# A change to a kernel

A Trainium2 kernel in raw Bass. Each change is traced through the code before it is run; then its result is given, and at the end why.

## The inputs

The reference program's inputs, by name, type and shape:

~~~text
x: float32 [1250, 768]
src: int32 [20000]
dst: int32 [20000]
edge_type_3: int32 [20000]
L0_gnn_W_fc: float32 [64, 64]
L0_gnn_attn_l: float32 [12, 64]
L0_gnn_attn_r: float32 [12, 64]
L0_gnn_W_res: float32 [64, 64]
L0_ffn_router_w: float32 [8, 768]
L0_ffn_w1: float32 [8, 768, 384]
L0_ffn_b1: float32 [8, 384]
L0_ffn_w2: float32 [8, 384, 768]
L0_ffn_b2: float32 [8, 768]
L1_gnn_W1: float32 [3, 768, 768]
L1_gnn_q1: float32 [768, 4]
L1_gnn_k1: float32 [768, 4]
L1_gnn_b1: float32 [768]
L1_gnn_W2: float32 [3, 768, 768]
L1_gnn_q2: float32 [768, 1]
L1_gnn_k2: float32 [768, 1]
L1_gnn_b2: float32 [768]
L1_ffn_g1: float32 [768]
L1_ffn_b1: float32 [768]
L1_ffn_g2: float32 [768]
L1_ffn_b2: float32 [768]
L1_ffn_Wr: float32 [768]
L1_ffn_br: float32 []
L1_ffn_Wq: float32 [768, 768]
L1_ffn_bq: float32 [768]
L1_ffn_Wk: float32 [768, 768]
L1_ffn_bk: float32 [768]
L1_ffn_Wv: float32 [768, 768]
L1_ffn_bv: float32 [768]
L1_ffn_Wo: float32 [768, 768]
L1_ffn_bo: float32 [768]
L1_ffn_Wm: float32 [768, 768]
L1_ffn_bm: float32 [768]
L1_ffn_W1: float32 [768, 384]
L1_ffn_bf1: float32 [384]
L1_ffn_W2: float32 [384, 768]
L1_ffn_bf2: float32 [768]
~~~

## The kernel

This version passes the check below. Parts that the changes do not touch are left out, as marked.

~~~python
from contextlib import ExitStack
import numpy as np
import concourse.bass as bass
from concourse import mybir
F32 = mybir.dt.float32
BF16 = mybir.dt.bfloat16
U16 = mybir.dt.uint16
I32 = mybir.dt.int32
FR = mybir.dt.float32r
ALU = mybir.AluOpType
ACT = mybir.ActivationFunctionType
AX_X = mybir.AxisListType.X
N = 1250
D = 768
E = 20000
R = 3
TP = 125
NT = N // TP
P = 128
ET = E // TP
# ... lines 21 to 24 left out
SEMAPHORES = 138
SOFTWARE_SEMAPHORES = 11
# ... lines 27 to 31 left out
class Scope:
    ROOM = 40
    def __init__(self, g, ctx):
        self.g, self.nc, self.ctx = g, g.nc, ctx
        if not g.semaphores_live and g.semaphores_used > len(g.semaphore_ids) - self.ROOM:
            g.nc.all_engine_barrier(sems_to_clear=g.semaphore_ids)
            g.semaphores_used = 0
    def sb(self, name, shape, dt=F32, side="left"):
        return self.ctx.enter_context(self.nc.sbuf_tensor(name, shape, dt, side=side))
    def ps(self, name, shape):
        return self.ctx.enter_context(self.nc.psum_tensor(name, shape, F32))
    def sem(self, name):
        handle = self.nc.alloc_semaphore(name, self.g.semaphore_ids[self.g.semaphores_used])
        self.g.semaphores_used += 1
        self.g.semaphores_live += 1
        self.ctx.callback(self.give_back, handle)
        return handle
# ... lines 49 to 53 left out
    def sems(self, name, n):
        return [self.sem(f"{name}{i}") for i in range(n)]
# ... lines 56 to 58 left out
    return bass.AP(tensor=ap.tensor, offset=offset, ap=[[0, partitions], [1, width]])
def chain(engine, sem):
    count = [0]
    def link(instruction):
        count[0] += 1
        instruction.then_inc(sem, 1)
        engine.wait_ge(sem, count[0])
# ... lines 66 to 79 left out
    def __init__(self, s):
        self.far = [s.sb(f"far{b}", [TP, N], BF16, side="right") for b in range(2)]
        self.counts = [s.sb(f"counts{i}", [TP, NT, 3 * TP], U16, side="right") for i in range(2)]
        self.far_out, self.counts_out = s.sems("far_out", 2), s.sems("counts_out", 2)
# ... lines 84 to 88 left out
def count_edges(g, x, src, dst, etype, stores):
    with ExitStack() as ctx:
        s = Scope(g, ctx)
        sb, sem = s.sb, s.sem
# ... lines 93 to 115 left out
        masks = [sb(f"masks{i}", [TP, R, N], BF16) for i in range(2)]
        sums = [s.ps(f"sums{b}", [TP, 3, 512]) for b in range(2)]
        turned = [s.ps(f"turned{b}", [TP, 512]) for b in range(2)]
# ... lines 119 to 141 left out
        def bound(engine, k, item):
            low, high = ((0, ET - 1), (4, ET + 3), (4, ET))[item]
# ... lines 144 to 360 left out
        last = pe.transpose(out[c // 3][:, (c % 3) * TP:(c % 3 + 1) * TP], rows[:, t, c * 128:(c + 1) * 128],
                            g.ident[0:TP, 0:TP])
    last.then_inc(tiled, 1)
def normalize(g, tag, src, dst, dstT, gamma=None, beta=None, eps=1e-5, beside=None, stats=None, ahead=None, stored=None):
    with ExitStack() as ctx:
# ... lines 366 to 375 left out
        rows_done, turned, copied = s.sem(f"{tag}_rows"), s.sem(f"{tag}_turned"), s.sem(f"{tag}_copied")
# ... lines 377 to 455 left out
def normalize_twice(g, x, z, n, nT, gamma, beta, keep_in, keys, eps=1e-5):
    with ExitStack() as ctx:
# ... lines 458 to 465 left out
        offset = s.sb("zn_offset", [TP, NT])
# ... lines 467 to 469 left out
        rows_done, turned, copied = s.sem("zn_rows"), s.sem("zn_turned"), s.sem("zn_copied")
# ... lines 471 to 531 left out
        last = dve.bn_stats(g.row_stats[:, t, i, :], rows[:, t, i * 384:(i + 1) * 384])
    return last
def project_gat(g, hT, w_fc, w_res, attn_l, attn_r, ft, res, ks, qd):
    H, DH = 12, 64
    with ExitStack() as ctx:
# ... lines 537 to 577 left out
        def _(pool):
            pool.memset(pair[:, :, :], 0.0).then_inc(zeroed, 1)
            pool.memset(score_w[:, :, :, :], 0.0).then_inc(zeroed, 1)
            pool.memset(ft[:, :, :, DH:DH + 1], 1.0).then_inc(zeroed, 1)
        @block.vector
        def _(dve):
# ... lines 584 to 592 left out
            for k in range(2):
                for lr in range(2):
                    first = lr * H + k
# ... lines 596 to 598 left out
            for i in range(MORE):
# ... lines 600 to 603 left out
                dve.tensor_tensor(g.far_u[:, n, :], g.far_u[:, n, :], mask[:, 2, :], op=ALU.min).then_inc(merged, 1)
            for t in range(NT):
# ... lines 606 to 613 left out
                dve.tensor_copy(qd[:, t, :], score_ps[t % 2][0:TP, H:2 * H]).then_inc(rest_out, 1)
# ... lines 615 to 617 left out
        def _(pe):
            pe.wait_ge(w_in, 96)
            for i in range(2):
                pe.transpose(out_ps[0][:, i, 0:DH], w2[:, i, :], g.ident[0:DH, 0:DH])
            pe.transpose(out_ps[0][0:DH, 2, 0:2 * H], attn[:, :], g.ident[0:2 * H, 0:2 * H]).then_inc(w_turned, 1)
# ... lines 623 to 638 left out
        def _(act):
            for t in range(NT):
                act.wait_ge(made, t + 1)
                act.activation(res[:, t, :].rearrange("p (c e) -> p c e", c=KC), chunks[t % 2][:, :, 1, :], ACT.Copy)
                act.activation(ft[:, t, :, 0:DH].rearrange("p (c k) e -> p c k e", k=2),
                               chunks[t % 2][:, :, 0, :].rearrange("p c (k e) -> p c k e", k=2),
# ... lines 645 to 651 stand in the diff
    RB = len(row)
    MB = 4
    with ExitStack() as ctx:
        s = Scope(g, ctx)
        least_all = s.sb(f"{tag}_least", [P, CH])
        least = least_all[0:TP, :]
        most = s.sb(f"{tag}_most", [TP, NT, CH])
        leaky = s.sb(f"{tag}_leaky", [TP, NT, CH])
        top = s.sb(f"{tag}_top", [TP, NT, heads])
        scoresT = s.sb(f"{tag}_rowsT", [2 * CH if score_of else CH, N])
        rowsT = scoresT[0:CH, :]
        low = s.sb(f"{tag}_low", [CH, 1])
        junk = junk or [s.sb(f"{tag}_junk{i}", [TP, N])[:, :] for i in range(2)]
        mask = [s.sb(f"{tag}_mask{i}", [P, N], BF16) for i in range(MB)] if mask_of else None
        turn_ps = s.ps(f"{tag}_turn", [2 * CH if score_of else CH, 3, 512])
        score_ps = s.ps(f"{tag}_score_ps", [TP, 512]) if score_of else None
        tile, weights = score_of or (None, None)
        in_parts = bool(score_of) and len(tile(0, 0, 1)) == 2
        STEP = TP + 1 if in_parts else TP
        weight_parts = [s.sb(f"{tag}_score_w{j}", [128, KC, 2 * CH], FR) for j in range(2)] if in_parts else None
        scored, scores_out, weights_split = s.sem(f"{tag}_scored"), s.sem(f"{tag}_scores_out"), s.sem(f"{tag}_w_split")
        turned, copied, low_done = s.sem(f"{tag}_turned"), s.sem(f"{tag}_copied"), s.sem(f"{tag}_low_done")
        out_done, low_out, least_in = s.sem(f"{tag}_rows_out"), s.sem(f"{tag}_low_out"), s.sem(f"{tag}_least_in")
        row_in, mask_in = s.sems(f"{tag}_row_in", RB), s.sems(f"{tag}_mask_in", MB)
        junked, v_chain, low_scaled = s.sem(f"{tag}_junked"), s.sem(f"{tag}_vc"), s.sem(f"{tag}_low_scaled")
# ... lines 677 to 686 left out
        def keep_shifted(act):
            act.wait_ge(out_done, 16)
            act.wait_ge(low_done, 1)
# ... lines 690 to 698 left out
        def _(pe):
            if score_of:
                if in_parts:
                    pe.wait_ge(weights_split, 2)
                for j, (t0, t1) in enumerate(groups):
                    out = turn_ps[:, j, 0:(t1 - t0) * STEP]
                    for c in range(KC):
                        if in_parts:
                            last = three(pe, out, [x[:, c, :] for x in weight_parts], tile(c, t0, t1),
                                         c == 0, c == KC - 1)
                        else:
                            last = pe.matmul(out, weights[:, c, :, :, :].rearrange("p i r h -> p (i r h)"),
                                             tile(c, t0, t1)[0], start=(c == 0), stop=(c == KC - 1))
                last.then_inc(turned, 1)
                pe.wait_ge(copied, 3)
                for t in range(NT):
                    last = pe.transpose(score_ps[:, t * 2 * CH:(t + 1) * 2 * CH], scoresT[:, t * TP:(t + 1) * TP],
                                        g.ident[0:2 * CH, 0:2 * CH])
                last.then_inc(scored, 1)
            else:
                for t in range(NT):
                    last = pe.transpose(turn_ps[:, t // 4, (t % 4) * TP:(t % 4 + 1) * TP], ks[:, t, :],
                                        g.ident[0:TP, 0:TP])
# ... lines 722 to 727 stand in the diff
                other.pool(pool)
        @block.scalar
        def _(act):
            if other:
                other.load(act)
            act.wait_ge(turned, 1)
            for j, (t0, t1) in enumerate(groups):
                act.activation(scoresT[:, t0 * TP:t1 * TP].rearrange("p (a b) -> p a b", b=TP),
                               turn_ps[:, j, 0:(t1 - t0) * STEP].rearrange("p (a b) -> p a b", b=STEP)[:, :, 0:TP],
                               ACT.Copy).then_inc(copied, 1)
            if score_of:
                act.wait_ge(scores_out, 1)
            act.activation(ks_low[:, :, :], ks[:, :, :], ACT.Copy, scale=0.2).then_inc(low_scaled, 1)
# ... lines 741 to 746 stand in the diff
                if m >= MB:
                    sp.wait_ge(junked, (m - MB + 1) * group)
                sp.dma_start(mask[m % MB][:, :], mask_of(m // NT, m % NT)).then_inc(mask_in[m % MB], 16)
            def load_rows(n):
                if n >= RB:
                    sp.wait_ge(junked, (n - RB + 1) * NT * group)
                src = bass.AP(tensor=g.rows_dram.tensor, offset=n * group * N, ap=[[0, P], [N, group], [1, N]])
                sp.dma_start(row[n % RB], src).then_inc(row_in[n % RB], 16)
# ... lines 755 to 757 left out
            if early:
                early.load(sp)
            sp.wait_ge(copied, 3)
            sp.dma_start(g.rows_dram[0:CH, :], rowsT).then_inc(out_done, 16)
            sp.wait_ge(out_done, 16)
            for n in range(RB - 1):
                load_rows(n)
            sp.wait_ge(low_done, 1)
            sp.dma_start(g.low_dram[0:CH, :], low[:, :]).then_inc(low_out, 16)
            sp.wait_ge(low_out, 16)
            sp.dma_start(least_all[:, :], rows_of(g.low_dram, P, 0, CH)).then_inc(least_in, 16)
            for n in range(NG):
                for t in range(NT if mask else 0):
                    if n * NT + t + MB < NG * NT:
                        load_masks(n * NT + t + MB)
                    if t == 0 and n + RB - 1 < NG:
# ... lines 774 to 779 stand in the diff
                sp.wait_ge(shift_out, 16)
        @block.vector
        def _(dve):
            link = chain(dve, v_chain)
            if in_parts:
                flat = weights[:, :, :, :, :].rearrange("p c i r h -> p c (i r h)")
                dve.tensor_copy(weight_parts[0][:, :, :], flat).then_inc(weights_split, 1)
                dve.wait_ge(weights_split, 1)
                dve.tensor_tensor(weight_parts[1][:, :, :], flat, weight_parts[0][:, :, :].bitcast(F32),
                                  op=ALU.subtract).then_inc(weights_split, 1)
            dve.wait_ge(copied, 3)
            dve.tensor_reduce(out=low[:, :], in_=rowsT, op=ALU.min, axis=AX_X).then_inc(low_done, 1)
            if score_of:
                dve.wait_ge(scored, 1)
# ... lines 794 to 800 stand in the diff
                    if mask:
                        dve.wait_ge(mask_in[m % MB], m // MB * 16 + 16)
                    for k in range(group):
                        i = m * group + k
                        c = n * group + k
                        if i >= 2:
                            dve.wait_ge(junked, i - 1)
                        far = mask[m % MB][0:TP, :] if mask else g.far_u[:, t, :]
                        dve.tensor_tensor_reduce(out=junk[i % 2], in0=row[n % RB][0:TP, k, :], in1=far,
                                                 scale=1.0, scalar=3 * FAR, op0=ALU.subtract, op1=ALU.max,
# ... lines 811 to 821 stand in the diff
                                       op=ALU.max))
            for r in range(rels):
                at = slice(r * heads, (r + 1) * heads)
                link(dve.tensor_tensor(shifted[:, :, 0, at], qd[:, :, at], top[:, :, :], op=ALU.subtract))
                link(dve.scalar_tensor_tensor(out=shifted[:, :, 1, at], in0=qd[:, :, at], scalar=0.2,
                                              in1=top[:, :, :], op0=ALU.mult, op1=ALU.subtract))
            dve.nop().then_inc(shift_ready, 1)
class RelationWeights:
    def __init__(self, s, g, layers, weights):
        self.g, self.layers, self.weights = g, layers, weights
        self.qk = [s.sb(f"relw_qk{n}", [128, KC, 2, q.shape[1]]) for n, (w, q, k) in enumerate(layers)]
        self.chunk = [s.sb(f"relw_chunk{i}", [128, D]) for i in range(2)]
        self.wT = [s.sb(f"relw_wT{i}", [128, KC, 128]) for i in range(2)]
        self.turn_ps = [s.ps(f"relw_turn{i}", [128, 2, 512]) for i in range(2)]
        self.out_ps = s.ps("relw_out", [128, 512])
        self.qk_in, self.chunk_in = s.sem("relw_qk_in"), s.sems("relw_chunk_in", 2)
        self.turned, self.copied, self.made = s.sem("relw_turned"), s.sem("relw_copied"), s.sem("relw_made")
        self.taken = s.sem("relw_taken")
        self.steps = [(n, r, c) for n in range(len(layers)) for r in range(R) for c in range(KC)]
    def load_chunk(self, act, i):
        n, r, c = self.steps[i]
        act.dma_start(self.chunk[i % 2][:, :], self.layers[n][0][r, c * 128:(c + 1) * 128, :]
# ... lines 844 to 853 left out
    def tensor(self, pe):
        pe.wait_ge(self.qk_in, 32 * len(self.layers))
        for i in range(len(self.steps) + 1):
            if i < len(self.steps):
                pe.wait_ge(self.chunk_in[i % 2], i // 2 * 16 + 16)
                if i >= 2:
                    pe.wait_ge(self.copied, i - 1)
                for f in range(KC):
                    last = pe.transpose(self.turn_ps[i % 2][:, f // 3, (f % 3) * 128:(f % 3 + 1) * 128],
                                        self.chunk[i % 2][:, f * 128:(f + 1) * 128], self.g.ident[:, :])
                last.then_inc(self.turned, 1)
            if i >= 1:
                n, r, c = self.steps[i - 1]
                H2 = 2 * self.weights[n].shape[4]
                at = (r * KC + c) * H2
                if n >= 1 and r == 0 and c == 0:
                    pe.wait_ge(self.taken, n)
                pe.wait_ge(self.copied, i)
                for f in range(KC):
                    last = pe.matmul(self.out_ps[:, at:at + H2], self.wT[(i - 1) % 2][:, f, :],
                                     self.qk[n][:, f, :, :].rearrange("p i h -> p (i h)"),
                                     start=(f == 0), stop=(f == KC - 1))
                last.then_inc(self.made, 1)
    def scalar(self, act):
        for i in range(len(self.steps)):
            act.wait_ge(self.turned, i + 1)
# ... lines 880 to 883 left out
            act.activation(self.wT[i % 2][:, :, :].rearrange("p (a b) d -> p a (b d)", a=2),
                           self.turn_ps[i % 2][:, :, 0:384], ACT.Copy).then_inc(self.copied, 1)
            if (i + 1) % (R * KC) == 0:
                n = i // (R * KC)
                H = self.weights[n].shape[4]
# ... lines 889 to 896 left out
class RelationValues:
    def __init__(self, s, g, tag, hT, w, b, bias):
        self.g, self.hT, self.w, self.b, self.bias = g, hT, w, b, bias
        self.bias_in, self.ends_set = s.sem(f"{tag}_bias_in"), s.sem(f"{tag}_ends_set")
        self.w_sb = [s.sb(f"{tag}_w{i}", [128, KC, D]) for i in range(2)]
        self.stage = [s.sb(f"{tag}_stage{i}", [P, D]) for i in range(3)]
        self.out_ps = [s.ps(f"{tag}_out{i}", [TP, 2, 512]) for i in range(2)]
        self.w_in, self.made, self.out = s.sems(f"{tag}_w_in", 2), s.sem(f"{tag}_made"), s.sem(f"{tag}_taken")
        self.sent = s.sems(f"{tag}_sent", 3)
# ... lines 906 to 917 left out
    def tensor(self, pe):
        for n in range(R * NT):
            r, t = divmod(n, NT)
            if t == 0:
                pe.wait_ge(self.w_in[r % 2], r // 2 * 16 + 16)
            if n >= 2:
                pe.wait_ge(self.out, n - 1)
            if n == R * NT - 4:
                self.turn_late(pe)
            for a in range(2):
                for c in range(KC):
                    last = pe.matmul(self.out_ps[n % 2][:, a, 0:384], self.hT[:, c, t * TP:(t + 1) * TP],
                                     self.w_sb[r % 2][:, c, a * 384:(a + 1) * 384], start=(c == 0), stop=(c == KC - 1))
            last.then_inc(self.made, 1)
# ... lines 932 to 955 left out
class WideRelationValues:
    HALF = D // 2
    def __init__(self, s, g, tag, parts, w, b, bias, stage):
        self.g, self.parts, self.w, self.b, self.bias, self.stage = g, parts, w, b, bias, stage
        self.raw = [s.sb(f"{tag}_raw{i}", [128, KC, self.HALF]) for i in range(2)]
        self.w_parts = [[s.sb(f"{tag}_w{i}{j}", [128, KC, self.HALF], FR) for j in range(2)] for i in range(2)]
        self.out_ps = [s.ps(f"{tag}_out{i}", [TP, 512]) for i in range(4)]
        self.bias_in, self.bias_added = s.sem(f"{tag}_bias_in"), s.sem(f"{tag}_bias_added")
        self.raw_in, self.high, self.low = s.sems(f"{tag}_raw_in", 2), s.sem(f"{tag}_high"), s.sem(f"{tag}_low")
        self.made, self.out = s.sem(f"{tag}_made"), s.sem(f"{tag}_out_taken")
        self.sent, self.ends_set = s.sems(f"{tag}_sent", 4), s.sem(f"{tag}_ends_set")
        self.halves = [(r, a) for r in range(R) for a in range(2)]
# ... lines 968 to 989 left out
    def tensor(self, pe):
        for n in range(len(self.halves) * NT):
            k, t = divmod(n, NT)
            if t == 0:
                pe.wait_ge(self.high, k + 1)
                pe.wait_ge(self.low, k + 1)
            if n >= 4:
                pe.wait_ge(self.out, n - 3)
            if n == len(self.halves) * NT - 8:
                self.turn_late(pe)
            for c in range(KC):
                last = three(pe, self.out_ps[n % 4][:, 0:self.HALF], [x[:, c, t, 0:TP] for x in self.parts],
                             [x[:, c, :] for x in self.w_parts[k % 2]], c == 0, c == KC - 1)
            last.then_inc(self.made, 1)
# ... lines 1004 to 1039 left out
class EarlyCounts:
    def __init__(self, s, g, tag):
        self.g = g
        self.tiles = [s.sb(f"{tag}_counts{i}", [P, KEYS], U16) for i in range(2)]
        self.loaded = s.sems(f"{tag}_counts_in", 2)
# ... lines 1045 to 1048 left out
def attend(g, tag, heads, width, ks, ks_low, shifted, finish, h_out, early):
    CH = ks.shape[2]
    rels = CH // heads
    BANKS, PAIRS, HALF = 8, NT // 2, NT // 2
# ... lines 1053 to 1055 left out
    with ExitStack() as ctx:
        s = Scope(g, ctx)
        rows_all = [s.sb(f"{tag}_rows{i}", [P, rels, 2, N]) for i in range(2)]
        rows = [x[0:TP, :, :, :] for x in rows_all]
        high = [s.sb(f"{tag}_high{i}", [TP, N]) for i in range(5)]
        lowb = [s.sb(f"{tag}_lowb{i}", [TP, N]) for i in range(3)]
# ... lines 1062 to 1068 left out
        acc = s.ps(f"{tag}_acc", [TP, BANKS, 512])
        rows_in = [s.sems(f"{tag}_rows_in{i}", rels) for i in range(2)]
        exp_done, max_done, wts_done, wts_used = (s.sem(f"{tag}_{n}") for n in ("exp", "max", "wts", "wts_used"))
# ... lines 1072 to 1086 left out
        def _(pe):
            pe.wait_ge(ones, VB)
            for i, (h, t, r) in enumerate(steps):
                first, final = i % per_head == 0, i % per_head == per_head - 1
# ... lines 1091 to 1100 left out
        def _(act):
# ... lines 1102 to 1106 left out
            for i, (h, t, r) in enumerate(steps):
# ... lines 1108 to 1117 left out
                act.activation(lowb[i % LB][:, :], rows[h % 2][:, r, 1, :], ACT.Exp,
                               bias=ks_low[:, t, c:c + 1]).then_inc(exp_done, 1)
# ... lines 1120 to 1122 left out
        def _(dve):
# ... lines 1124 to 1149 left out
            def larger(i):
                dve.wait_ge(exp_done, i + 1)
                dve.tensor_tensor(high[i % HB][:, :], high[i % HB][:, :], lowb[i % LB][:, :],
                                  op=ALU.max).then_inc(max_done, 1)
            larger(0)
            for i, (h, t, r) in enumerate(steps):
# ... lines 1156 to 1160 left out
                dve.wait_ge(max_done, i + 1)
                dve.scalar_tensor_tensor(out=wts[i % HB][:, :], in0=high[i % HB][:, :], scalar=1.0,
                                         in1=counts_of(i), op0=ALU.min, op1=ALU.mult).then_inc(wts_done, 1)
# ... lines 1164 to 1174 left out
        def _(sp):
            def load_rows(h, r):
                src = bass.AP(tensor=g.shift_dram.tensor, offset=(r * heads + h) * N, ap=[[0, P], [CH * N, 2], [1, N]])
                sp.dma_start(rows_all[h % 2][:, r, :, :], src).then_inc(rows_in[h % 2][r], 16)
            def load_counts(n):
                if n >= CB:
                    sp.wait_ge(wts_done, (n - CB + 1) * rels)
# ... lines 1182 to 1190 left out
            load_rows(0, 0)
            load_values(0)
            for r in range(1, rels):
                load_rows(0, r)
                load_values(r)
            for i, (h, t, r) in enumerate(steps):
# ... lines 1197 to 1202 left out
                    load_counts(n + CB - 1)
                if i % per_head >= 6 and i % per_head < 6 + rels and h + 1 < heads:
                    if h:
                        sp.wait_ge(exp_done, h * per_head)
                    load_rows(h + 1, i % per_head - 6)
        @block.gpsimd
# ... lines 1209 to 1215 stand in the diff
    pieces = [(0, 512), (512, 1024), (1024, N)]
    steps = [(h, t) for h in range(H) for t in range(NT)]
    COPY, TURN, TAKE = 3, 5, 7
# ... lines 1219 to 1230 stand in the diff
        shares = s.sb(f"{tag}_shares", [TP, NT, DV])
# ... lines 1232 to 1239 stand in the diff
        zeroed, cleared = s.sem(f"{tag}_zeroed"), s.sem(f"{tag}_cleared")
        fills = ([g.sorted_dram[k * P:(k + 1) * P, :] for k in range(SLOT_TILES + 2)]
                 + [g.slot_dram[k * P:(k + 1) * P, :] for k in range(2 * N // P, SLOT_TILES)])
        block = s.block()
        wts = high
        @block.tensor
        def _(pe):
            for t in range(NT):
                last = pe.transpose(acc[1][0:2 * H, t // 4, (t % 4) * TP:(t % 4 + 1) * TP],
                                    shifted[:, t, :, :].rearrange("p a c -> p (a c)"), g.ident[0:TP, 0:TP])
            last.then_inc(turned, 1)
            pe.wait_ge(copied, 2)
            def turn_sums(h):
                pe.wait_ge(sums_out, h + 1)
                if h >= 1:
                    pe.wait_ge(taken, h)
                for d in range(NT):
                    last = pe.transpose(back[:, d // HALF, (d % HALF) * WIDTH:(d % HALF + 1) * WIDTH],
# ... lines 1258 to 1263 stand in the diff
                for b, (c0, c1) in enumerate(pieces):
                    last = pe.matmul(acc[h % 2][0:WIDTH, b, 0:c1 - c0], ft[:, t, h, :], wts[i % HB][:, c0:c1],
                                     start=(t == 0), stop=(t == NT - 1))
                last.then_inc(multiplied, 1)
                if t == TURN and h >= 1:
                    turn_sums(h - 1)
# ... lines 1270 to 1279 stand in the diff
                    act.wait_ge(sums_turned, h)
# ... lines 1281 to 1286 stand in the diff
                    act.wait_ge(multiplied, i - HB + 1)
                if i >= LB:
                    act.wait_ge(max_done, i - LB + 1)
                act.activation(high[i % HB], rows[h % 2][:, 0, :], ACT.Exp, bias=ks[:, t, h:h + 1])
                act.activation(lowb[i % LB], rows[h % 2][:, 1, :], ACT.Exp,
                               bias=ks_low[:, t, h:h + 1]).then_inc(exp_done, 1)
# ... lines 1293 to 1296 left out
        def _(dve):
            link = chain(dve, v_chain)
            def larger(i):
                dve.wait_ge(exp_done, i + 1)
                dve.tensor_tensor(high[i % HB], high[i % HB], lowb[i % LB],
                                  op=ALU.max).then_inc(max_done, 1)
            def take_out(h):
# ... lines 1304 to 1308 left out
                link(dve.tensor_tensor(shares[:, :, :].rearrange("p (a d) w -> p a d w", a=2), by_tile[:, :, :, 0:DV],
                                       recip[:, :].rearrange("p (a d) -> p a d", a=2).unsqueeze(3)
                                       .to_broadcast([TP, 2, HALF, DV]), op=ALU.mult))
                at = slice(h * DV, (h + 1) * DV)
                dve.tensor_tensor(res[:, :, at], res[:, :, at], shares[:, :, :], op=ALU.add).then_inc(taken, 1)
            larger(0)
            for i, (h, t) in enumerate(steps):
                if i + 1 < len(steps):
                    larger(i + 1)
                dve.wait_ge(max_done, i + 1)
                dve.scalar_tensor_tensor(out=wts[i % HB], in0=high[i % HB], scalar=1.0,
                                         in1=g.counts_u[:, t, :], op0=ALU.min, op1=ALU.mult).then_inc(wts_done, 1)
                if t == TAKE and h >= 1:
                    take_out(h - 1)
            take_out(H - 1)
            dve.wait_ge(taken, H)
        @block.sync
        def _(sp):
# ... lines 1327 to 1338 stand in the diff
            sp.wait_ge(cleared, 16 * len(fills))
        @block.gpsimd
        def _(pool):
            pool.memset(zeros[:, :], 0.0).then_inc(zeroed, 1)
def attend_wide(g, tag, ks, ks_low, shifted, room, finish):
    CH = ks.shape[2]
    SPAN = 4
    units = [(d, min(d + SPAN, NT)) for d in range(0, NT, SPAN)]
    W = SPAN * TP
    COLS = D + 2
    pieces = [(0, 512), (512, COLS)]
    steps = [(u, r, t) for u in range(len(units)) for t in range(NT) for r in range(CH)]
    per_unit = NT * CH
    with ExitStack() as ctx:
        s = Scope(g, ctx)
        flat = room[:, :, :].rearrange("p t d -> p (t d)")
        rows_all = [flat[:, i * 2 * CH * W:(i + 1) * 2 * CH * W].rearrange("p (r i w) -> p r i w", r=CH, i=2)
                    for i in range(2)]
        rows = [x[0:TP, :, :, :] for x in rows_all]
        high = [s.sb(f"{tag}_high{i}", [TP, W]) for i in range(4)]
        lowb = [s.sb(f"{tag}_lowb{i}", [TP, W]) for i in range(3)]
        HB, LB, PB = len(high), len(lowb), 3
        wts = high
# ... lines 1362 to 1368 left out
        acc = s.ps(f"{tag}_acc", [TP, SPAN, 2, 512])
        rows_in, counts_in, value_in = s.sems(f"{tag}_rows_in", 2), s.sems(f"{tag}_counts_in", NT), s.sems(f"{tag}_value_in", 3)
        exp_done, max_done, wts_done = s.sem(f"{tag}_exp"), s.sem(f"{tag}_max"), s.sem(f"{tag}_wts_done")
# ... lines 1372 to 1388 left out
        def _(pe):
            for i, (u, r, t) in enumerate(steps):
                d0, d1 = units[u]
                first, final = i % per_unit == 0, i % per_unit == per_unit - 1
# ... lines 1393 to 1402 left out
        def _(act):
            act.wait_ge(ends, 3)
            def weigh(i):
# ... lines 1406 to 1414 left out
                act.activation(lowb[i % LB][:, 0:w], rows[u % 2][:, r, 1, 0:w], ACT.Exp,
                               bias=ks_low[:, t, r:r + 1]).then_inc(exp_done, 1)
# ... lines 1417 to 1429 left out
        def _(dve):
# ... lines 1431 to 1446 left out
            def weigh(i):
# ... lines 1448 to 1451 left out
                dve.tensor_tensor(high[i % HB][:, 0:w], high[i % HB][:, 0:w], lowb[i % LB][:, 0:w],
                                  op=ALU.max).then_inc(max_done, 1)
                dve.wait_ge(max_done, i + 1)
# ... lines 1455 to 1457 left out
                dve.scalar_tensor_tensor(out=wts[i % HB][:, 0:w], in0=high[i % HB][:, 0:w], scalar=1.0,
                                         in1=by_relation, op0=ALU.min, op1=ALU.mult).then_inc(wts_done, 1)
            weigh(0)
            for i, (u, r, t) in enumerate(steps):
# ... lines 1462 to 1465 left out
                dve.tensor_tensor(value_parts[i % PB][1][:, :], values[i % 3][:, :],
                                  value_parts[i % PB][0][:, :].bitcast(F32), op=ALU.subtract).then_inc(value_low, 1)
                dve.wait_ge(wts_high, i + 1)
                dve.tensor_tensor(parts_of(wts_parts[i % PB][1], w), by_tile(wts[i % HB], w),
                                  parts_of(wts_parts[i % PB][0], w).bitcast(F32), op=ALU.subtract).then_inc(wts_low, 1)
# ... lines 1471 to 1475 left out
        def _(sp):
            def load_rows(u):
                d0, d1 = units[u]
                w = (d1 - d0) * TP
                for r in range(CH):
                    src = bass.AP(tensor=g.shift_dram.tensor, offset=r * N + d0 * TP, ap=[[0, P], [CH * N, 2], [1, w]])
                    sp.dma_start(rows_all[u % 2][:, r, :, 0:w], src).then_inc(rows_in[u % 2], 16)
            load_rows(0)
            for i, (u, r, t) in enumerate(steps):
# ... lines 1485 to 1491 left out
                if i % per_unit == 4 and u >= 1 and u + 1 < len(units):
                    sp.wait_ge(exp_done, u * per_unit)
# ... lines 1494 to 1499 left out
def gat_layer(g, x, src, dst, etype, w_fc, w_res, attn_l, attn_r, layers, weights):
    nc = g.nc
    H, DH = 12, 64
    stored = ExitStack()
    stores = CountStores(Scope(g, stored))
    count_edges(g, x, src, dst, etype, stores)
    with ExitStack() as ctx:
        s = Scope(g, ctx)
        ks = s.sb("gat_ks", [TP, NT, H])
        qd = s.sb("gat_qd", [TP, NT, H])
        ks_low = s.sb("gat_ks_low", [TP, NT, H])
        shifted = s.sb("gat_shifted", [TP, NT, 2, H])
        res = s.sb("gat_res", [TP, NT, D])
        with ExitStack() as inner:
            si = Scope(g, inner)
            ft = si.sb("gat_ft", [TP, NT, H, DH + 1])
            with ExitStack() as inmost:
                hT = Scope(g, inmost).sb("gat_hT", [128, KC, N])
# ... lines 1518 to 1529 stand in the diff
        def _(dve):
            for t in range(NT):
                dve.scalar_tensor_tensor(out=g.x[:, t, :], in0=res[:, t, :], scalar=0.0, in1=g.x[:, t, :],
                                         op0=ALU.max, op1=ALU.add).then_inc(added, 1)
            dve.wait_ge(added, NT)
def scratch(g):
# ... lines 1536 to 1538 left out
    g.rows_dram = nc.dram_tensor("rows_dram", (24, N), F32).ap()
    g.shift_dram = nc.dram_tensor("shift_dram", (24, N), F32).ap()
# ... lines 1541 to 1547 left out
class ExpertWeights:
    def __init__(self, s, w1, w2):
        X, rows, F = w1.shape
        self.size = rows // 128 * F
        self.sources = (w1, w2)
        self.raw = [s.sb(f"moe_raw{n}", [128, self.size]) for n in range(2)]
        self.parts = [[s.sb(f"moe_w{n}{j}", [128, 2 * self.size], FR) for j in range(2)] for n in range(2)]
        self.zeros = s.sb("moe_zeros", [128, self.size])
# ... lines 1556 to 1561 left out
    def split(self, pool, n, e, high_done, high_count, ready):
        high, low = self.parts_of(n, e)
        pool.tensor_tensor(high, self.raw[n][:, :], self.zeros[:, :], op=ALU.add).then_inc(high_done, 1)
        pool.wait_ge(high_done, high_count)
        pool.tensor_tensor(low, self.raw[n][:, :], high.bitcast(F32), op=ALU.subtract).then_inc(ready, 1)
class RouterLogits:
    def __init__(self, s, g, hT, router_w, logit_ps, expert_weights, first_in):
        X = router_w.shape[0]
        self.g, self.hT, self.router_w, self.logit_ps, self.X = g, hT, router_w, logit_ps, X
        self.expert_weights, self.first_in = expert_weights, first_in
        self.rw = s.sb("logit_w", [X, D])
        self.rwT = s.sb("logit_wT", [128, KC, X])
        self.rows = s.sb("logit_rows", [X, N])
        self.row_ps = s.ps("logit_row", [X, 3, 512])
        self.w_in, self.w_turned, self.w_copied = s.sem("logit_w_in"), s.sem("logit_w_turned"), s.sem("logit_w_copied")
        self.high, self.low = s.sem("logit_high"), s.sem("logit_low")
        self.rows_made, self.rows_out, self.made = s.sem("logit_rows_made"), s.sem("logit_rows_out"), s.sem("logit_made")
# ... lines 1579 to 1586 left out
    def make_high(self, act, t):
        for n in range(2):
            if t == 4 * n + 4:
                if n == 0:
                    act.wait_ge(self.first_in, 32)
                act.activation(self.expert_weights.parts_of(n, 0)[0], self.expert_weights.raw[n][:, :],
                               ACT.Copy).then_inc(self.high, 1)
    def make_low(self, dve):
        for n in range(2):
            dve.wait_ge(self.high, n + 1)
            high, low = self.expert_weights.parts_of(n, 0)
# ... lines 1598 to 1607 left out
    def tensor(self, pe, t, copied):
        for k, (a, b) in enumerate(TOKENS):
            if t != (b - 1) // TP:
                continue
            if k == 0:
                pe.wait_ge(self.w_copied, 1)
            pe.wait_ge(copied, 2 * (t + 1))
            for c in range(KC):
                last = pe.matmul(self.row_ps[:, k, 0:b - a], self.rwT[:, c, :], self.hT[:, c, a:b],
                                 start=(c == 0), stop=(c == KC - 1))
            last.then_inc(self.rows_made, 1)
# ... lines 1619 to 1630 left out
def route(g, logit_ps, X, gate, rank, expert_weights):
    with ExitStack() as ctx:
# ... lines 1633 to 1636 left out
        before = s.sb("route_before", [TP, X, X])
        top = s.sb("route_top", [TP, NT])
        v_chain, before_done, shifted, exp_done = s.sem("route_vc"), s.sem("route_before_done"), s.sem("route_shifted"), s.sem("route_exp")
# ... lines 1640 to 1678 left out
    pe.matmul(out, still[0], moving[0], start=first, stop=False)
    pe.matmul(out, still[0], moving[1], start=False, stop=False)
    return pe.matmul(out, still[1], moving[0], start=False, stop=final)
SLOT_TILES = -(-2 * N // P) + 8
def assign_slots(g, h, rank, gate, x_experts, slots, gates, b2, gateT, table_i):
    X = x_experts
    with ExitStack() as ctx:
# ... lines 1686 to 1690 left out
        total = s.sb("slot_total", [TP, NT + 1, X])
# ... lines 1692 to 1699 left out
        after = s.sb("slot_after", [1, X - 1, SLOT_TILES])
# ... lines 1701 to 1801 left out
def experts(g, b1, expert_weights, table):
    X, F = b1.shape
    FC = F // 128
    with ExitStack() as ctx:
# ... lines 1806 to 1808 left out
        rows = [s.sb(f"moe_rows{u}", [P, D]) for u in range(2)]
        rowsT = [[s.sb(f"moe_rowsT{u}{j}", [128, KC, P], FR) for j in range(2)] for u in range(2)]
# ... lines 1811 to 1813 left out
        turn_ps = s.ps("moe_turn", [128, 2, 512])
# ... lines 1815 to 1818 left out
        rows_in, turned, high_out, low_out = s.sems("moe_rows_in", 2), s.sem("moe_turned"), s.sem("moe_high_out"), s.sem("moe_low_out")
# ... lines 1820 to 1954 left out
        def _(act):
            def load_rows(i, u):
                act.dma_start(rows[u][:, :], g.sorted_dram[bass.ds((i * 2 + u) * P, P), :]).then_inc(rows_in[u], 16)
# ... lines 1958 to 1989 left out
def combine(g, slots, gates):
    with ExitStack() as ctx:
        s = Scope(g, ctx)
        rows = [s.sb(f"comb_rows{i}", [TP, D]) for i in range(6)]
        stats_done = s.sem("comb_stats")
        rows_in, added = [s.software_sem(f"comb_rows_in{i}") for i in range(6)], s.sem("comb_added")
# ... lines 1996 to 2019 left out
def moe_layer(g, router_w, w1, b1, w2, b2):
    X = router_w.shape[0]
    with ExitStack() as ctx:
# ... lines 2023 to 2026 left out
        with ExitStack() as both:
            expert_weights = ExpertWeights(Scope(g, both), w1, w2)
            with ExitStack() as inner:
                si = Scope(g, inner)
# ... lines 2031 to 2044 left out
    return bass.AP(tensor=g.far_dram.tensor, offset=r * N + t * TP * R * N, ap=[[R * N, P], [1, N]])
# ... lines 2046 to 2049 left out
        turned, copied, low_out, ends_set = (s.sem(f"parts_{x}") for x in ("turned", "copied", "low_out", "ends_set"))
# ... lines 2051 to 2080 left out
def rgat_layers(g, w1, b1, w2, b2, weights):
    with ExitStack() as ctx:
# ... lines 2083 to 2085 left out
        for layer, (tag, w) in enumerate((("rg1", w1), ("rg2", w2))):
            H = weights[layer].shape[4]
# ... lines 2088 to 2128 left out
QT = PICKED // 2
HEADS = 12
DH = D // HEADS
class KeyWeights:
    def __init__(self, s, wk, w_sb):
        self.wk, self.w_sb, self.w_in = wk, w_sb, s.sem("pick_wk_in")
# ... lines 2135 to 2143 left out
        junk = free[:, 4 * N + D:4 * N + 3 * D].rearrange("p (a d) -> p a d", a=2)
# ... lines 2145 to 2151 left out
        total = s.sb("pick_total", [TP, 1])
        ps = s.ps("pick_ps", [128, 512])
        turn_ps = [s.ps(f"pick_turn{i}", [QT, 512]) for i in range(2)]
# ... lines 2155 to 2160 left out
        small_in, ready, scored, turned, score_out, srow_in = (
            s.sem(f"pick_{x}") for x in ("small_in", "ready", "scored", "turned", "score_out", "srow_in"))
        weighed, ranked, v_chain, dots, copied = (
            s.sem(f"pick_{x}") for x in ("weighed", "ranked", "vc", "dots", "copied"))
# ... lines 2165 to 2295 left out
        weights = {"mix": 0, "value": 1, "query": 2}
# ... lines 2297 to 2362 left out
        total = s.sb("att_total", [QT, len(units)])
# ... lines 2364 to 2370 left out
        turn_ps = s.ps("att_turn", [TP, 512])
# ... lines 2372 to 2374 left out
        scored, topped, exp_done, scaled, turned, turned_out = (
            s.sem(f"att_{x}") for x in ("scored", "topped", "exp", "scaled", "turned", "turned_out"))
# ... lines 2377 to 2511 left out
class FeedWeights:
    def __init__(self, s, g, w1, b1, w2, b2):
        self.g, self.sources = g, (w1, b1, w2, b2)
        F = w1.shape[1]
        self.up_w = s.sb("ff_up_w", [128, KC, F])
        self.down_w = s.sb("ff_down_w", [128, F // 128, D])
        self.b1_cols = s.sb("ff_b1", [128, F // 128])
        self.b2_row = s.sb("ff_b2", [1, D])
        self.up_in, self.down_in, self.x_in = s.sem("ff_up_in"), s.sem("ff_down_in"), s.sem("ff_x_in")
# ... lines 2521 to 2602 left out
            keep = sa.sb("keep", [TP, NT])
# ... lines 2604 to 2633 left out
    total = SEMAPHORES + SOFTWARE_SEMAPHORES
    first = min(i for i in free if all(k in free for k in range(i, i + total)))
# ... lines 2636 to 2639 left out
        g.ident = s.sb("ident", [128, 128])
# ... lines 2641 to 2650 left out
            g.far_u = sf.sb("far_u", [TP, NT, N], BF16)
# ... lines 2652 to 2671 left out
~~~

## The check

Each version is built for the chip and then run in the instruction-level simulator with its race detector on. The run must end, and the outputs must be finite and agree with the reference within bounds. A version can fail by a data race, a semaphore race, a deadlock, NaN or inf, wrong values, a read of memory that it has not written, or a refusal by the build. The simulator fills memory that was never written with NaN and refuses most reads of bytes that still belong to an earlier tile.

## Change 1, to the kernel above

~~~diff
--- before.py
+++ after.py
@@ -645,7 +645,7 @@
                                ACT.Copy).then_inc(values_out, 1)
             act.wait_ge(values_out, NT)
 def greatest(g, tag, heads, group, row, mask_of, ks, qd, ks_low, shifted, score_of=None, beside=None,
-             junk=None, early=None):
+             junk=None, early=None, heads_first=None):
     CH = ks.shape[2]
     rels = CH // heads
     NG = CH // group
@@ -722,6 +722,9 @@
                 last.then_inc(turned, 1)
             if other:
                 other.tensor(pe)
+            if heads_first:
+                pe.wait_ge(copied, 3)
+                heads_first.tensor(pe, turn_ps)
         if other:
             @block.gpsimd
             def _(pool):
@@ -741,6 +744,11 @@
             if other:
                 other.scalar(act)
             act.wait_ge(low_scaled, 1)
+            if heads_first:
+                act.wait_ge(out_done, 16)
+                act.wait_ge(low_done, 1)
+                heads_first.keep(act, turn_ps, rowsT)
+                heads_first.exponentials(act, junked, CH * NT)
         @block.sync
         def _(sp):
             def load_masks(m):
@@ -774,6 +782,8 @@
                         load_rows(n + RB - 1)
                 if not mask and n + RB - 1 < NG:
                     load_rows(n + RB - 1)
+            if heads_first:
+                heads_first.load_rows(sp, rowsT)
             if score_of:
                 sp.wait_ge(shift_copied, 3)
                 sp.dma_start(g.shift_dram[0:2 * CH, :], scoresT[:, :]).then_inc(shift_out, 16)
@@ -794,7 +804,23 @@
                 parts = score_ps[:, 0:NT * 2 * CH].rearrange("p (t i c) -> p t i c", i=2, c=CH)
                 dve.tensor_copy(qd[:, :, :], parts[:, :, 1, :])
                 dve.tensor_copy(ks[:, :, :], parts[:, :, 0, :]).then_inc(scores_out, 1)
+            def bounded(a, b):
+                all_tiles = least[:, a:b].unsqueeze(1).to_broadcast([TP, NT, b - a])
+                link(dve.tensor_tensor(most[:, :, a:b], most[:, :, a:b], all_tiles, op=ALU.max))
+                link(dve.tensor_tensor(most[:, :, a:b], most[:, :, a:b], qd[:, :, a:b], op=ALU.add))
+                link(dve.scalar_tensor_tensor(out=leaky[:, :, a:b], in0=most[:, :, a:b], scalar=0.2,
+                                              in1=most[:, :, a:b], op0=ALU.mult, op1=ALU.max))
+            first = heads_first.HEADS if heads_first else 0
             for n in range(NG):
+                if first and n == first:
+                    dve.wait_ge(junked, first * NT)
+                    dve.wait_ge(least_in, 16)
+                    bounded(0, first)
+                    dve.tensor_tensor(heads_first.shifted[:, :, 0, :], qd[:, :, 0:first], leaky[:, :, 0:first],
+                                      op=ALU.subtract)
+                    link(dve.scalar_tensor_tensor(out=heads_first.shifted[:, :, 1, :], in0=qd[:, :, 0:first], scalar=0.2,
+                                                  in1=leaky[:, :, 0:first], op0=ALU.mult, op1=ALU.subtract))
+                    dve.nop().then_inc(heads_first.ready, 1)
                 dve.wait_ge(row_in[n % RB], n // RB * 16 + 16)
                 for t in range(NT):
                     m = n * NT + t
@@ -811,11 +837,7 @@
                                                  accum_out=most[:, t, c:c + 1]).then_inc(junked, 1)
             dve.wait_ge(junked, CH * NT)
             dve.wait_ge(least_in, 16)
-            all_tiles = least[:, :].unsqueeze(1).to_broadcast([TP, NT, CH])
-            link(dve.tensor_tensor(most[:, :, :], most[:, :, :], all_tiles, op=ALU.max))
-            link(dve.tensor_tensor(most[:, :, :], most[:, :, :], qd[:, :, :], op=ALU.add))
-            link(dve.scalar_tensor_tensor(out=leaky[:, :, :], in0=most[:, :, :], scalar=0.2, in1=most[:, :, :],
-                                          op0=ALU.mult, op1=ALU.max))
+            bounded(first, CH)
             link(dve.tensor_copy(top[:, :, :], leaky[:, :, 0:heads]))
             for r in range(1, rels):
                 link(dve.tensor_tensor(top[:, :, :], top[:, :, :], leaky[:, :, r * heads:(r + 1) * heads],
@@ -1209,7 +1231,48 @@
         def _(pool):
             for i in range(VB):
                 pool.memset(stream[i][:, width:width + 1], 1.0).then_inc(ones, 1)
-def attend_narrow(g, tag, ks, ks_low, shifted, ft, res):
+class EarlyHeads:
+    HEADS, STEPS = 2, 2
+    def __init__(self, s, g, tag, ks, ks_low):
+        self.g, self.ks, self.ks_low = g, ks, ks_low
+        G = self.HEADS
+        self.rows_all = [s.sb(f"{tag}_rows{i}", [P, 2, N]) for i in range(G)]
+        self.lowb_all = [s.sb(f"{tag}_lowb{i}", [P, N]) for i in range(self.STEPS)]
+        self.shifted = s.sb(f"{tag}_early_shifted", [TP, NT, 2, G])
+        masks = g.far_u[:, :, :].rearrange("p t n -> p (t n)").bitcast(F32)
+        self.high = [masks[:, i * N:(i + 1) * N] for i in range(NT // 2)]
+        self.rows_in, self.exp_done = s.sems(f"{tag}_rows_in", G), s.sem(f"{tag}_exp")
+        self.ready, self.turned = s.sem(f"{tag}_early_ready"), s.sem(f"{tag}_early_turned")
+        self.copied, self.out = s.sem(f"{tag}_early_copied"), s.sem(f"{tag}_early_out")
+    def tensor(self, pe, turn_ps):
+        G = self.HEADS
+        pe.wait_ge(self.ready, 1)
+        for t in range(NT):
+            last = pe.transpose(turn_ps[0:2 * G, t // 4, (t % 4) * TP:(t % 4 + 1) * TP],
+                                self.shifted[:, t, :, :].rearrange("p a c -> p (a c)"), self.g.ident[0:TP, 0:TP])
+        last.then_inc(self.turned, 1)
+    def keep(self, act, turn_ps, rowsT):
+        act.wait_ge(self.turned, 1)
+        for j, (t0, t1) in enumerate(((0, 4), (4, 8), (8, NT))):
+            act.activation(rowsT[0:2 * self.HEADS, t0 * TP:t1 * TP], turn_ps[0:2 * self.HEADS, j, 0:(t1 - t0) * TP],
+                           ACT.Copy).then_inc(self.copied, 1)
+    def exponentials(self, act, junked, total):
+        for t in range(self.STEPS):
+            act.wait_ge(junked, total - NT + 2 * t + 2)
+            if t == 0:
+                act.wait_ge(self.rows_in[0], 16)
+            act.activation(self.high[t], self.rows_all[0][0:TP, 0, :], ACT.Exp, bias=self.ks[:, t, 0:1])
+            act.activation(self.lowb_all[t][0:TP, :], self.rows_all[0][0:TP, 1, :], ACT.Exp,
+                           bias=self.ks_low[:, t, 0:1]).then_inc(self.exp_done, 1)
+    def load_rows(self, sp, rowsT):
+        G, shift_dram = self.HEADS, self.g.shift_dram
+        sp.wait_ge(self.copied, 3)
+        sp.dma_start(shift_dram[0:2 * G, :], rowsT[0:2 * G, :]).then_inc(self.out, 16)
+        sp.wait_ge(self.out, 16)
+        for h in range(G):
+            src = bass.AP(tensor=shift_dram.tensor, offset=h * N, ap=[[0, P], [G * N, 2], [1, N]])
+            sp.dma_start(self.rows_all[h][:, :, :], src).then_inc(self.rows_in[h], 16)
+def attend_narrow(g, tag, ks, ks_low, shifted, ft, res, early):
     H = ks.shape[2]
     WIDTH = ft.shape[3]
     DV = WIDTH - 1
@@ -1219,12 +1282,11 @@
     HALF = NT // 2
     with ExitStack() as ctx:
         s = Scope(g, ctx)
-        rows_all = [s.sb(f"{tag}_rows{i}", [P, 2, N]) for i in range(2)]
+        rows_all = early.rows_all
         rows = [x[0:TP, :, :] for x in rows_all]
-        shiftedT = rows[1][0:2 * H, 0, :]
-        masks = g.far_u[:, :, :].rearrange("p t n -> p (t n)").bitcast(F32)
-        high = [masks[:, i * N:(i + 1) * N] for i in range(NT // 2)]
-        lowb = [s.sb(f"{tag}_lowb{i}", [TP, N])[:, :] for i in range(4)]
+        shiftedT = s.sb(f"{tag}_shiftedT", [2 * H, N])[:, :]
+        high = early.high
+        lowb = [x[0:TP, :] for x in early.lowb_all] + [s.sb(f"{tag}_lowb{i}", [TP, N])[:, :] for i in range(early.STEPS, 4)]
         HB, LB = len(high), len(lowb)
         sumsT = s.sb(f"{tag}_sumsT", [WIDTH, N])
         recip = s.sb(f"{tag}_recip", [TP, NT])
@@ -1232,8 +1294,8 @@
         acc = [s.ps(f"{tag}_acc{i}", [128, 3, 512]) for i in range(2)]
         back = s.ps(f"{tag}_back", [TP, 2, 512])
         turned, copied, rows_out = s.sem(f"{tag}_turned"), s.sem(f"{tag}_copied"), s.sem(f"{tag}_rows_out")
-        rows_in = s.sems(f"{tag}_rows_in", 2)
-        exp_done, max_done, wts_done = s.sem(f"{tag}_exp"), s.sem(f"{tag}_max"), s.sem(f"{tag}_wts_done")
+        rows_in = early.rows_in
+        exp_done, max_done, wts_done = early.exp_done, s.sem(f"{tag}_max"), s.sem(f"{tag}_wts_done")
         multiplied, sums_out, sums_turned = s.sem(f"{tag}_multiplied"), s.sem(f"{tag}_sums_out"), s.sem(f"{tag}_sums_turned")
         taken, v_chain = s.sem(f"{tag}_taken"), s.sem(f"{tag}_vc")
         zeros = s.sb(f"{tag}_zeros", [P, D])
@@ -1258,6 +1320,8 @@
                                         sumsT[:, d * TP:(d + 1) * TP], g.ident[0:WIDTH, 0:WIDTH])
                 last.then_inc(sums_turned, 1)
             for i, (h, t) in enumerate(steps):
+                if t == 0 and h == 1:
+                    pe.wait_ge(copied, 2)
                 if t == 0 and h >= 2:
                     pe.wait_ge(sums_out, h - 1)
                 pe.wait_ge(wts_done, i + 1)
@@ -1270,10 +1334,11 @@
             turn_sums(H - 1)
         @block.scalar
         def _(act):
-            act.wait_ge(turned, 1)
-            act.activation(shiftedT[:, 0:8 * TP].rearrange("p (a b) -> p a b", a=2), acc[1][0:2 * H, 0:2, 0:4 * TP],
-                           ACT.Copy).then_inc(copied, 1)
-            act.activation(shiftedT[:, 8 * TP:N], acc[1][0:2 * H, 2, 0:2 * TP], ACT.Copy).then_inc(copied, 1)
+            def copy_shifted():
+                act.wait_ge(turned, 1)
+                act.activation(shiftedT[:, 0:8 * TP].rearrange("p (a b) -> p a b", a=2), acc[1][0:2 * H, 0:2, 0:4 * TP],
+                               ACT.Copy).then_inc(copied, 1)
+                act.activation(shiftedT[:, 8 * TP:N], acc[1][0:2 * H, 2, 0:2 * TP], ACT.Copy).then_inc(copied, 1)
             def copy_sums(h):
                 act.wait_ge(multiplied, (h + 1) * NT)
                 if h >= 1:
@@ -1281,6 +1346,10 @@
                 act.activation(sumsT[:, :], acc[h % 2][0:WIDTH, :, :].rearrange("p a b -> p (a b)")[:, 0:N],
                                ACT.Copy).then_inc(sums_out, 1)
             for i, (h, t) in enumerate(steps):
+                if i < early.STEPS:
+                    continue
+                if i == early.STEPS + 4:
+                    copy_shifted()
                 if t == 0:
                     act.wait_ge(rows_in[h % 2], h // 2 * 16 + 16)
                 if i >= HB:
@@ -1327,12 +1396,11 @@
             sp.wait_ge(copied, 2)
             sp.dma_start(g.rows_dram[0:2 * H, :], shiftedT).then_inc(rows_out, 16)
             sp.wait_ge(rows_out, 16)
-            for h in range(H):
-                if h >= 2:
-                    sp.wait_ge(exp_done, (h - 1) * NT)
+            for h in range(early.HEADS, H):
+                sp.wait_ge(exp_done, (h - 1) * NT)
                 src = bass.AP(tensor=g.rows_dram.tensor, offset=h * N, ap=[[0, P], [H * N, 2], [1, N]])
                 sp.dma_start(rows_all[h % 2][:, :, :], src).then_inc(rows_in[h % 2], 16)
-                if h == 1:
+                if h == 2:
                     sp.wait_ge(zeroed, 1)
                     for fill in fills:
                         sp.dma_start(fill, zeros[:, :]).then_inc(cleared, 16)
@@ -1518,12 +1586,13 @@
                 normalize(g, "gat_ln", g.x, res, hT, stats=g.row_stats, stored=stores)
                 stored.close()
                 project_gat(g, hT, w_fc, w_res, attn_l, attn_r, ft, res, ks, qd)
+            early = EarlyHeads(si, g, "gat2", ks, ks_low)
             with ExitStack() as inmost:
                 sm = Scope(g, inmost)
-                row = [sm.sb(f"gat_row{i}", [P, 1, N])[:, :, :] for i in range(3)]
+                row = [x[:, :].unsqueeze(1) for x in early.lowb_all] + [sm.sb("gat_row2", [P, 1, N])[:, :, :]]
                 greatest(g, "gat", H, 1, row, None, ks, qd, ks_low, shifted,
-                         beside=lambda sc: RelationWeights(sc, g, layers, weights))
-            attend_narrow(g, "gat2", ks, ks_low, shifted, ft, res)
+                         beside=lambda sc: RelationWeights(sc, g, layers, weights), heads_first=early)
+            attend_narrow(g, "gat2", ks, ks_low, shifted, ft, res, early)
         added = s.sem("gat_added")
         block = s.block()
         @block.vector
~~~

### Trace

1. Hunks in diff order.
 - `greatest` gains `heads_first=None`.
 - PE: after `other.tensor(pe)`, waits `copied` 3, then `heads_first.tensor` writes `turn_ps[0:4, ...]`.
 - ACT: after `low_scaled`, waits `out_done` and `low_done`, then `keep` (turn_ps to rowsT) and `exponentials` (into `high[t]`, `lowb_all[t]`).
 - SP: `heads_first.load_rows` goes through `shift_dram` to `rows_all`.
 - DVE: `bounded(a, b)` replaces three whole-width ops; at n == 2 it makes `heads_first.shifted` and increments `ready`.
 - Class `EarlyHeads`: rows_all 2 x [128,2,1250], lowb_all 2 x [128,1250], shifted, `high` over `g.far_u`, 7 semaphores.
 - `attend_narrow`: takes rows, high, lowb, `rows_in` and `exp_done` from `early`; `shiftedT` becomes its own [24,1250] buffer.
 - PE: a new `pe.wait_ge(copied, 2)` at h == 1, t == 0.
 - ACT: the copies into `shiftedT` become `copy_shifted()`, called at `i == early.STEPS + 4`; steps 0 and 1 are skipped.
 - SP: row loads start at h = 2; the fills are issued at h == 2.
 - `gat_layer`: creates `early`, and `row` reuses `lowb_all`.

2. Early `bounded`. H = 12, group = 1, so NG = 12, CH = 12, rels = 1. At n == 2 DVE has waited `junked` 20, so columns 0 and 1 of `most` are finished. `least_in` needs only `low_done`, which came before the loop. `leaky[:, :, 0:2]` equals `top` there, because rels is 1. The first `shifted` write has no increment, but the linked one behind it on the same in-order queue is waited for before `dve.nop().then_inc(heads_first.ready, 1)`. The Trainium skill says a nop increment alone is no completion signal; the link's wait stands before it, so it closes. At the end `bounded(2, 12)` covers the other columns.

3. PE and `turn_ps`. Are the old contents still being read? `pe.wait_ge(copied, 3)` follows ACT's three reads. The outputs are [4,125] in banks 0 to 2, and the operand is [125,4] against `ident[0:TP, 0:TP]`. ACT reads after `self.turned` 1. No bank is shared at one time, so this closes.

4. `keep` overwrites `rowsT[0:4]`. Its readers are the DMA to rows_dram (`out_done` 16) and the minimum (`low_done` 1); ACT waits for both. SP then waits early `copied` 3, stores 4 rows, waits `out` 16, and reads rows h and h + 2 by `[G * N, 2]`, G = 2. That matches the (a c) order. Closes.

5. `exponentials` against the row buffers and far_u. Rows n use `row[n % 3]`: n = 9 uses lowb_all[0], n = 10 uses lowb_all[1], n = 11 uses row2. The waits are `junked` 120 - 10 + 2 = 112 and 114, above the 110 that ends n = 10. `high[0]` covers far_u tiles 0 and 1, last read at increments 111 and 112; `high[1]` covers tiles 2 and 3, at 113 and 114. Closes exactly. `rows_in[0]` 16 comes from SP, whose last `load_rows(11)` needs `junked` 90; no cycle there.

6. Semaphores held across `greatest`. `early` keeps 7 live, so no clear can fall at the scopes inside. Would the 138 ids run out? The number used before `project_gat` depends on left-out lines, so no total can be formed. The same holds for SBUF: during `greatest` about 20,160 bytes are added per partition, but `counts_u` and other residents are in left-out lines. Neither gives a finding.

7. Counters entering `attend_narrow`. `exp_done` stands at 2 once the early work is done; `larger(0)` and `larger(1)` wait for 1 and 2. The first step ACT issues is i = 2, raising it to 3. SP's wait for h = 2 is `exp_done` 10, the end of head 0. `rows_in[1]` is awaited by ACT at h = 1 for 16, and at h = 2 `rows_in[0]` for 32. Counts agree.

8. PE start of `attend_narrow`. The unchanged lines read: `last.then_inc(turned, 1)` and, directly after, `pe.wait_ge(copied, 2)`, before `turn_sums` and the step loop. Does a hunk remove that wait? The hunk at 1232 ends with `zeros`, old line 1239; counting on through `zeroed, cleared`, the two lines of `fills`, `block`, `wts` and the PE body puts the wait at 1251. The next hunk starts at 1258, on the continuation line with `sumsT`. Both hunks have the same new-minus-old offset, 62, so nothing between them changed. The wait stays, and the new one at h == 1 is in addition to it.

9. ACT by hand, HB = len(high) = 5, LB = 4.
 - i = 0, 1: `continue`.
 - i = 2, 3: no wait shown in force; writes high[2], high[3] and lowb[2], lowb[3]; `exp_done` reaches 4.
 - i = 4: `i >= LB`, waits `max_done` 1, met by DVE's `larger(0)`; `exp_done` becomes 5.
 - i = 5: `i == early.STEPS + 4` is 5 == 6, false. `if i >= HB` holds, so ACT waits `multiplied` 5 - 5 + 1 = 1.
 - i = 6: would call `copy_shifted()`, the only place that increments this `copied`.

10. Can `multiplied` reach 1 otherwise? Its increment, `last.then_inc(multiplied, 1)`, is in PE's step loop, behind the wait of step 8. PE waits for `copied` 2, which ACT gives only at i = 6; ACT at i = 5 waits for `multiplied` 1, which PE gives only after `copied` 2. Before the change, ACT copied at its very start, so the wait was harmless. DVE can make weights 0 to 4, but they do not raise `multiplied`. SP is also held at `sp.wait_ge(copied, 2)`. The cycle is closed on every schedule.

11. Remaining places. `shiftedT` in its own buffer no longer overlaps rows[1], so loaded head 1 survives. The added wait at h == 1 would guard `acc[1]` until its copy has ended. Lowb slots 0 and 1 are sliced to [TP, N] and agree in shape with slots 2 and 3.

12. Weighing: the early path in `greatest` orders its accesses. Space and semaphore ids rest on unseen lines. The certain fault is the retained `pe.wait_ge(copied, 2)` against a `copy_shifted()` delayed past ACT's first `multiplied` wait. The forecast is a hang in `attend_narrow`, with PE, ACT and SP waiting for ever.

Verdict before the run: it deadlocks (chance of passing: 3 in 100).

### Result

The version deadlocked.

~~~text
DeadlockException: Deadlock detected!
simulate(): machine quiescent with 17 timeline(s) still parked — deadlock:
  core 0 I-5804: parked on SemWait { wait: SyncWait { sync_type: semaphore, id: 197, ant_name: Some("gat2_copied"), wait_mode: sem_ge_imm, wait_value: Some(2), wait_reg: None }, receive_overhead_ns: 12 }
  core 0 I-6448: parked on SemWait { wait: SyncWait { sync_type: semaphore, id: 201, ant_name: Some("gat2_multiplied"), wait_mode: sem_ge_imm, wait_value: Some(1), wait_reg: None }, receive_overhead_ns: 4 }
  core 0 I-6977: parked on SemWait { wait: SyncWait { sync_type: semaphore, id: 161, ant_name: Some("gat2_exp"), wait_mode: sem_ge_imm, wait_value: Some(6), wait_reg: None }, receive_overhead_ns: 7 }
[cut]
~~~

## Trying a fix

Steps 8 to 10 found this cycle: `gat2_copied` at 2 is PE's retained wait and `gat2_multiplied` at 1 is ACT's at i = 5; `gat2_exp` at 6 is `larger(5)`, held behind it. The repair drops PE's early wait; the one at h == 1 still guards `acc[1]`.

~~~diff
--- before.py
+++ after.py
@@ -1311,5 +1311,4 @@
                                     shifted[:, t, :, :].rearrange("p a c -> p (a c)"), g.ident[0:TP, 0:TP])
             last.then_inc(turned, 1)
-            pe.wait_ge(copied, 2)
             def turn_sums(h):
                 pe.wait_ge(sums_out, h + 1)
~~~

Head 0 multiplies into `acc[0]`, so PE can raise `multiplied` without the copies; ACT passes i = 5, copies at i = 6 and frees SP and head 1. `acc[1]` keeps its turned scores until the wait at h == 1. Head 1's rows are already loaded, and head 2's need `exp_done` 10, which ACT reaches alone. The risk left is a later race that the hang hid, or one in left-out lines; the printed counts show none. Chance of passing: 90 in 100.

The patched version passed the check.

The run confirms that removing PE's early wait ends the hang; the patched version was not run on a chip. It is a cure: the wait at h == 1 keeps `acc[1]`, and no part of the change is given up. The forecast's "which ACT reaches alone" is false: at i = 9 ACT waits for `multiplied` 5 and `max_done` 6, so PE and DVE must advance too.

## Why change 1 failed

The rule comes from the code and the message: two in-order queues hang when each waits for an increment that stands behind the other's wait. VectorE's `larger(5)` is held behind that cycle and is not a part of it. In the passing kernel before the change, ScalarE made both copies before its loop, which protected the wait. A chip executing these waits would hang too (not run).

The trace in hindsight. The forecast was right, and for the real cause; steps 8 to 10 decided it. One detail of step 10 is false: VectorE makes weights 0 to 3, not 0 to 4, because at i = 4 it calls `larger(5)` before it makes weight 4, and that call waits for `exp_done` 6. The slip does not touch the cycle, since weights do not raise `multiplied`. Step 6 left space and semaphore ids open because lines are left out; the build succeeded and the patched version passed, which settles both for the check. Step 11's reading of the wait at h == 1 as a guard of `acc[1]` agrees with that pass; it is the only tensor-engine wait on `copied` left in that block, but the wait for `wts_done` 11 behind it orders `acc[1]` too. The runs showed no second fault.

To carry over. When a change moves an increment later in its engine's queue, look for every old wait on its semaphore, and check that no wait which that engine meets before the increment depends on an increment that stands behind one of them.
